# A change to a kernel

A Trainium2 kernel in Tile for eight cores. Each change is traced through the code before it is run; then its result is given, and at the end why.

## The inputs

From the reference program:

~~~python
kernel_name = 'mk_hybrid_d1_jaxref_r8_80ab53'
~~~

The reference program's inputs, by name, type and shape, before any split over the cores:

~~~text
L0_attn_a_x: bfloat16 [2, 1024, 128]
L0_attn_a_Wq: bfloat16 [128, 128]
L0_attn_a_Wk: bfloat16 [128, 128]
L0_attn_a_Wv: bfloat16 [128, 128]
L0_attn_a_Wo: bfloat16 [128, 128]
L0_attn_b_W_in: bfloat16 [128, 136]
L0_attn_b_b_in: bfloat16 [136]
L0_attn_b_W_g: bfloat16 [136, 8]
L0_attn_b_b_g: bfloat16 [8]
L0_attn_b_W_out: bfloat16 [136, 128]
L0_attn_b_b_out: bfloat16 [128]
L0_ffn_gate_w: bfloat16 [16, 128]
L0_ffn_gate_bias: bfloat16 [16]
L0_ffn_gate_proj: bfloat16 [16, 176, 128]
L0_ffn_up_proj: bfloat16 [16, 176, 128]
L0_ffn_down_proj: bfloat16 [16, 128, 176]
L0_ffn_shared_gate_w: bfloat16 [352, 128]
L0_ffn_shared_up_w: bfloat16 [352, 128]
L0_ffn_shared_down_w: bfloat16 [128, 352]
~~~

## The kernel

This version passes the check below.

~~~python
from contextlib import ExitStack
import numpy as np
import ml_dtypes
import concourse.bass as bass
from concourse import mybir
from concourse.libnrt import get_dma_mask_from_physical, logical_to_physical_core_id
F32 = mybir.dt.float32
F16 = mybir.dt.float16
F32R = mybir.dt.float32r
BF16 = mybir.dt.bfloat16
ALU = mybir.AluOpType
ACTF = mybir.ActivationFunctionType
NCH = 22
NC2 = 11
NSH = 3
ISH = 352
UEV = (1, 3, 5, 6)
CWP = ((1, 2, 4, 5), (1, 3))
TLAG = 3
TLH = (5, 2)
DVW = (5, 7, 9, 11, 12)
PMW = (0, 1)
PMH = ()
def input_shard_spec():
    return {"L0_attn_a_x": ("core_a", None, None)}
def _rope_tab(tok):
    fr = 1.0 / 10000.0 ** (np.arange(0, 8, 2, dtype=np.float64) / 8)
    ang = np.asarray(tok, np.float64)[..., None] * fr
    c, s = np.cos(ang), np.sin(ang)
    tab = np.zeros(ang.shape[:-1] + (16,))
    tab[..., 0:8:2] = c
    tab[..., 1:8:2] = c
    tab[..., 8:16:2] = -s
    tab[..., 9:16:2] = s
    return tab.astype(np.float32)
def _consts():
    p = np.arange(128)
    kv = _rope_tab(p[:, None] * 8 + np.arange(8)[None, :]).reshape(128, 128)
    own = np.zeros((8, 128, 40), np.float32)
    for r in range(8):
        q = r % 4
        own[r, :, 0:16] = _rope_tab(q * 256 + p)
        own[r, :, 16:32] = _rope_tab(q * 256 + 128 + p)
        own[r, :, 32 + r] = 1.0
    ident = np.eye(128)
    cen = np.eye(128) - 1.0 / 128
    head = p // 8
    m128 = (head[:, None] == head[None, :]) / 1024.0
    m16 = (head[:, None] == np.arange(16)[None, :]) / 1024.0
    tb = np.broadcast_to(-np.arange(16) * 1e-30, (128, 16))
    perm = np.zeros((128, 2, 2, 128), ml_dtypes.bfloat16)
    for s in range(2):
        tok = 4 * (p % 64) + 2 * s + p // 64
        perm[tok % 128, tok // 128, s, p] = 1.0
    perm = np.ascontiguousarray(perm.reshape(128, 512))
    cb = np.concatenate([ident, cen, m128, m16, tb], 1).astype(ml_dtypes.bfloat16)
    pack = np.concatenate([np.ascontiguousarray(cb).view(np.float32), kv], 1)
    return np.ascontiguousarray(pack), own, perm
def kernel(tc, ins, outs):
    nc = tc.nc
    out = outs[0]
    x = ins["L0_attn_a_x"]
    pack_np, own_np, perm_np = _consts()
    own_d = nc.inline_tensor(own_np.reshape(8 * 128, 40), name="c_own")
    perm_d = nc.inline_tensor(perm_np, name="c_perm")
    pack_d = nc.inline_tensor(pack_np, name="c_pack")
    with (
        nc.allow_low_precision("fp16 activations"),
        nc.allow_non_contiguous_dma("weight layouts"),
        tc.sbuf_pool(name="sb", bufs=1) as sb,
        tc.sbuf_pool(name="wk", bufs=2) as wk,
        tc.psum_pool(name="pw", bufs=6) as pw,
        tc.psum_pool(name="pm", bufs=1) as pm,
        tc.psum_pool(name="py", bufs=1) as py,
    ):
        V, S, G, T = nc.vector, nc.scalar, nc.gpsimd, nc.tensor
        def ps_w(shape, dt=F32):
            return pw.tile(shape, dt, name="w", tag="w")
        def ps_m(shape, dt=F32):
            return pm.tile(shape, dt, name="m", tag="m")
        def ps_y(shape, dt=F32):
            return py.tile(shape, dt, name="y", tag="y")
        out_s = sb.tile([128, 4, 2, 256], BF16, name="out_s")
        ex = sb.tile([8, 8, 2], F32, name="ex")
        S.preload_act_table_set("silu_and_others")
        xa = sb.tile([128, 10, 128], BF16, name="xa")
        xb, xo = xa[:, 0:8, :], xa[:, 8:10, :]
        nc.sync.dma_start(out=xb, in_=x[0].rearrange("(p n) h -> p n h", n=8))
        pid = nc.sync.partition_id()
        r4 = pid % 4
        def load(q, shape, src, nm, dt=BF16):
            t = sb.tile(shape, dt, name=nm)
            q.dma_start(out=t[:], in_=src)
            return t
        w3 = sb.tile([128, 3, 128], BF16, name="w3")
        xT = sb.tile([128, 8, 128], BF16, name="xT")
        xoT = sb.tile([128, 2, 128], BF16, name="xoT")
        pack = load(nc.scalar, [128, 336], pack_d[:, :], "pack", F32)
        nc.scalar.dma_start(out=w3[:, 1, :], in_=ins["L0_attn_a_Wk"][:, :])
        nc.scalar.dma_start(out=w3[:, 2, :], in_=ins["L0_attn_a_Wv"][:, :])
        nc.scalar.dma_start(out=w3[:, 0, :], in_=ins["L0_attn_a_Wq"][:, :])
        own_x = x[0, bass.ds(r4 * 256, 256), :]
        nc.sync.dma_start(out=xo, in_=own_x.rearrange("(s t) h -> t s h", s=2))
        nc.sync.dma_start_transpose(out=xT[:], in_=x[0].rearrange("(p n) h -> p (n h)", n=8))
        nc.sync.dma_start_transpose(out=xoT[:].rearrange("h s t -> h (s t)"), in_=own_x)
        own = load(nc.sync, [128, 40], own_d[bass.ds(pid * 128, 128), :], "own", F32)
        wo = load(nc.gpsimd, [128, 128], ins["L0_attn_a_Wo"][:, :], "wo")
        gw = load(nc.gpsimd, [16, 128], ins["L0_ffn_gate_w"][:, :], "gw")
        gbias = load(nc.gpsimd, [128, 16], ins["L0_ffn_gate_bias"][:].partition_broadcast(128), "gbias")
        gT = sb.tile([128, NCH, 128], BF16, name="gT")
        uT = sb.tile([128, NCH, 128], BF16, name="uT")
        gsT = sb.tile([128, NSH * 128], BF16, name="gsT")
        usT = sb.tile([128, NSH * 128], BF16, name="usT")
        sd_n = sb.tile([128, NSH * 128], BF16, name="sd_n")
        for t in (gsT, usT, sd_n):
            nc.gpsimd.memset(t[:, ISH:], 0.0)
        dn_n = sb.tile([128, 2, 8, 176], BF16, name="dn_n")
        gv = ins["L0_ffn_gate_proj"].rearrange("(a b) i h -> a (b i) h", a=2).rearrange("a (p c) h -> a p (c h)", c=NC2)
        uv = ins["L0_ffn_up_proj"].rearrange("(a b) i h -> a (b i) h", a=2).rearrange("a (p c) h -> a p (c h)", c=NC2)
        dv = ins["L0_ffn_down_proj"].rearrange("(a b) h i -> a h b i", a=2)
        nc.sync.dma_start_transpose(out=gsT[:, 0:ISH], in_=ins["L0_ffn_shared_gate_w"][:, :])
        nc.sync.dma_start_transpose(out=usT[:, 0:ISH], in_=ins["L0_ffn_shared_up_w"][:, :])
        nc.sync.dma_start_transpose(out=gT[:, 0:NC2, :], in_=gv[0])
        nc.sync.dma_start_transpose(out=uT[:, 0:NC2, :], in_=uv[0])
        nc.sync.dma_start_transpose(out=gT[:, NC2:, :], in_=gv[1])
        nc.sync.dma_start_transpose(out=uT[:, NC2:, :], in_=uv[1])
        nc.sync.dma_start(out=sd_n[:, 0:ISH], in_=ins["L0_ffn_shared_down_w"][:, :])
        nc.sync.dma_start(out=dn_n[:, 0], in_=dv[0])
        nc.sync.dma_start(out=dn_n[:, 1], in_=dv[1])
        win = load(nc.sync, [128, 136], ins["L0_attn_b_W_in"][:, :], "win")
        wg = load(nc.sync, [128, 8], ins["L0_attn_b_W_g"][0:128, :], "wg")
        wg8 = load(nc.sync, [8, 8], ins["L0_attn_b_W_g"][128:136, :], "wg8")
        wout = load(nc.sync, [128, 128], ins["L0_attn_b_W_out"][0:128, :], "wout")
        perm = load(nc.sync, [128, 512], perm_d[:, :], "perm")
        wout8 = load(nc.sync, [8, 128], ins["L0_attn_b_W_out"][128:136, :], "wout8")
        bin_c = load(nc.sync, [128, 1], ins["L0_attn_b_b_in"][0:128].unsqueeze(1), "bin_c")
        bin8 = load(nc.sync, [8, 1], ins["L0_attn_b_b_in"][128:136].unsqueeze(1), "bin8")
        bro = sb.tile([128, 144], BF16, name="bro")
        nc.sync.dma_start(out=bro[:, 0:128], in_=ins["L0_attn_b_b_out"][:].partition_broadcast(128))
        nc.sync.dma_start(out=bro[:, 128:136], in_=ins["L0_attn_b_b_g"][:].partition_broadcast(128))
        nc.sync.dma_start(out=bro[:, 136:144], in_=ins["L0_attn_b_b_in"][128:136].partition_broadcast(128))
        cb = pack[:, 0:208].bitcast(BF16)
        tkv = pack[:, 208:336].rearrange("p (n c) -> p n c", n=8)
        ident = cb[:, 0:128]
        cen = cb[:, 128:256]
        m128 = cb[:, 256:384]
        m16 = cb[:, 384:400]
        tb = cb[:, 400:416]
        V.memset(ex[:], 0.0)
        ET = mybir.EngineType
        with tc.manual_schedule(engines={ET.PE, ET.DVE, ET.Activation, ET.Pool}), ExitStack() as stack:
            mhalf = sb.tile([128, 1], F32, name="mhalf")
            V.memset(mhalf[:], -0.5)
            zer = sb.tile([8, 256], F32, name="zer")
            V.memset(zer[:], 0.0)
            s5 = sb.tile([8, 2, 5], F32, name="s5")
            V.memset(s5[:], 0.0)
            wz = sb.tile([128, 512], BF16, name="wz")
            V.memset(wz[:], 0.0)
            def warm(k):
                if k:
                    pdt = ps_w([128, 512])
                    for _ in range(k):
                        T.matmul(pdt[:], lhsT=wz[:, 0:128], rhs=wz[:], start=True, stop=True)
            warm(6)
            g8 = [sb.tile([128, 2, 8], F32, name=f"g8_{i}") for i in range(2)]
            for t in g8:
                V.memset(t[:], -1e30)
            ones32 = sb.tile([1, 128], F32, name="ones32")
            V.memset(ones32[:], 1.0)
            eps32 = sb.tile([1, 32], F32, name="eps32")
            V.memset(eps32[:], 1e-6 / 1024)
            pwc = ps_w([128, 3, 128])
            T.matmul(pwc[:, 1:3, :].rearrange("p a b -> p (a b)"), lhsT=cen, rhs=w3[:, 1:3, :].rearrange("p a b -> p (a b)"), start=True, stop=True)
            T.matmul(pwc[:, 0, :], lhsT=cen, rhs=w3[:, 0, :], start=True, stop=True)
            wkv = sb.tile([128, 3, 128], F16, name="wkv")
            wq = sb.tile([128, 2, 128], F16, name="wq")
            S.copy(out=wkv[:, 0::2, :], in_=pwc[:, 1:3, :])
            S.copy(out=wkv[:, 1, 0::2], in_=pwc[:, 1, 1::2])
            S.copy(out=wkv[:, 1, 1::2], in_=pwc[:, 1, 0::2])
            ident16 = sb.tile([128, 128], F16, name="ident16")
            ident32 = sb.tile([128, 128], F32, name="ident32")
            G.tensor_copy(out=ident16[:], in_=ident)
            G.tensor_copy(out=ident32[:], in_=ident)
            identr = sb.tile([128, 128], F32R, name="identr")
            G.tensor_copy(out=identr[:], in_=ident)
            tk16 = sb.tile([128, 8, 16], F16, name="tk16")
            G.tensor_copy(out=tk16[:], in_=tkv)
            to16 = sb.tile([128, 2, 16], F16, name="to16")
            st = sb.tile([128, 10, 6], F32, name="st")
            for i in range(10):
                V.bn_stats(out=st[:, i, :], in_=xa[:, i, :])
            vd = sb.tile([128, 10], F32, name="vd")
            vm = sb.tile([128, 10], F32, name="vm")
            V.tensor_tensor(vd[:], st[:, :, 1], st[:, :, 4], ALU.subtract)
            V.tensor_tensor(vm[:], st[:, :, 2], st[:, :, 5], ALU.add)
            V.scalar_tensor_tensor(out=vd[:], in0=vd[:], scalar=0.25, in1=vd[:], op0=ALU.mult, op1=ALU.mult)
            V.tensor_scalar(vm[:], vm[:], 1.0 / 128, 1e-5, ALU.mult, ALU.add)
            V.tensor_tensor(vd[:], vm[:], vd[:], ALU.add)
            rsa = sb.tile([128, 10], F32, name="rsa")
            G.tensor_tensor(rsa[:, 8:10], vd[:, 8:10], mhalf[:].to_broadcast([128, 2]), ALU.pow)
            G.tensor_tensor(rsa[:, 0:8], vd[:, 0:8], mhalf[:].to_broadcast([128, 8]), ALU.pow)
            r2 = sb.tile([128, 10], F32, name="r2")
            V.reciprocal(r2[:], vd[:])
            V.tensor_copy(out=wq[:, 0, :], in_=pwc[:, 0, :])
            V.tensor_copy(out=wq[:, 1, 0::2], in_=pwc[:, 0, 1::2])
            V.tensor_copy(out=wq[:, 1, 1::2], in_=pwc[:, 0, 0::2])
            rso = rsa[:, 8:10]
            dT = sb.tile([128, NCH + NSH, 128], BF16, name="dT")
            dp = sb.tile([128, 2, NC2, 128], BF16, name="dp")
            def down_a(a, e=S):
                (e.copy if e is S else e.tensor_copy)(out=dp[:, a], in_=dn_n[:, a].rearrange("h b i -> h (b i)").rearrange("h (p c) -> h c p", c=NC2))
                nc.sync.dma_start_transpose(out=dT[:, a * NC2 : (a + 1) * NC2, :], in_=dp[:, a].rearrange("h c p -> h (c p)"))
            def down_1(k):
                c0, c1 = 2 * k, min(2 * k + 2, NC2)
                S.copy(out=dp[:, 1, c0:c1], in_=dn_n[:, 1].rearrange("h b i -> h (b i)").rearrange("h (p c) -> h c p", c=NC2)[:, c0:c1])
                if k == 5:
                    nc.sync.dma_start_transpose(out=dT[:, NC2 : 2 * NC2, :], in_=dp[:, 1].rearrange("h c p -> h (c p)"))
            def down_s():
                nc.sync.dma_start_transpose(out=dT[:, NCH:, :], in_=sd_n[:])
            gR = sb.tile([128, NCH, 128], F32R, name="gR")
            uR = sb.tile([128, NCH, 128], F32R, name="uR")
            gsR = sb.tile([128, NSH * 128], F32R, name="gsR")
            usR = sb.tile([128, NSH * 128], F32R, name="usR")
            k16 = sb.tile([128, 8, 128], F16, name="k16")
            vk = ps_y([128, 2, 256])[:, 0, 0:129]
            kr = sb.tile([128, 4, 256], F16, name="kr")
            vs = sb.tile([128, 8, 129], F16, name="vs")
            t12 = sb.tile([128, 8, 2, 128], F16, name="t12")
            def k_pair(j):
                pk = ps_w([128, 2, 256])
                for i in range(2):
                    T.matmul(pk[:, i, :], lhsT=xT[:, 2 * j + i, :], rhs=wkv[:, 0:2, :].rearrange("p a b -> p (a b)"), start=True, stop=True)
                return pk
            def rope(eng, dst, src, tab, n):
                for a in range(2):
                    eng.tensor_tensor(
                        dst[:, :, a, :].rearrange("p n (h e) -> p n h e", e=8),
                        src[:, :, 128 * a : 128 * a + 128].rearrange("p n (h e) -> p n h e", e=8),
                        tab[:, :, 8 * a : 8 * a + 8].unsqueeze(2).to_broadcast([128, n, 16, 8]), ALU.mult,
                    )
            def k_direct(j):
                pk = k_pair(j)
                rope(V, t12[:, 2 * j : 2 * j + 2], pk, tkv[:, 2 * j : 2 * j + 2], 2)
            def k_act(j):
                pk = k_pair(j)
                S.copy(out=kr[:, 2 * j : 2 * j + 2, :], in_=pk[:])
            def k_sum(n0, n):
                V.tensor_tensor(k16[:, n0 : n0 + n, :], t12[:, n0 : n0 + n, 0, :], t12[:, n0 : n0 + n, 1, :], ALU.add)
                V.tensor_scalar(k16[:, n0 : n0 + n, :], k16[:, n0 : n0 + n, :], 0.0, None, ALU.max)
            pv = []
            def v_mm(j):
                pv.append(ps_w([128, 4, 128]))
                for i in range(4):
                    T.matmul(pv[j][:, i, :], lhsT=xT[:, 4 * j + i, :], rhs=wkv[:, 2, :], start=True, stop=True)
            k_act(0)
            k_direct(2)
            k_act(1)
            k_direct(3)
            pq = ps_m([128, 2, 256])
            for s in range(2):
                T.matmul(pq[:, s, :], lhsT=xoT[:, s, :], rhs=wq[:].rearrange("p a b -> p (a b)"), start=True, stop=True)
            v_mm(0)
            v_mm(1)
            qkv = sb.tile([128, 2, 256], F16, name="qkv")
            for s in range(2):
                S.activation(qkv[:, s, :], pq[:, s, :], ACTF.Copy, scale=rso[:, s : s + 1])
            q12 = sb.tile([128, 2, 2, 128], F16, name="q12")
            G.tensor_copy(out=to16[:].rearrange("p s c -> p (s c)"), in_=own[:, 0:32])
            rope(G, q12, qkv, to16, 2)
            G.tensor_copy(out=vs[:, :, 128], in_=rsa[:, 0:8])
            G.memset(out_s[:], 0.0)
            gwT = sb.tile([128, 16], F32, name="gwT")
            b2 = sb.tile([128, 16], F32, name="b2")
            def gate_weights():
                pg = ps_m([128, 16], BF16)
                T.transpose(pg[:], gw[:], ident[0:16, 0:16])
                gwt = sb.tile([128, 16], BF16, name="gwt")
                S.copy(out=gwt[:], in_=pg[:])
                pg = ps_m([128, 16])
                T.matmul(pg[:], lhsT=cen, rhs=gwt[:], start=True, stop=True)
                S.copy(out=gwT[:], in_=pg[:])
                G.tensor_scalar(b2[:], gbias[:], 0.5, None, ALU.add)
            gate_weights()
            for n in (4, 5, 6, 7):
                S.activation(vs[:, n, 0:128], pv[n // 4][:, n % 4, :], ACTF.Copy, scale=r2[:, n : n + 1])
            k_sum(4, 4)
            rope(V, t12[:, 0:4], kr, tk16[:, 0:4], 4)
            V.tensor_tensor(vs[:, 0:4, 0:128], pv[0][:], r2[:, 0:4].unsqueeze(2).to_broadcast([128, 4, 128]), ALU.mult)
            k_sum(0, 4)
            NK = (4, 5, 6, 7, 0, 1, 2, 3)
            for j, n in enumerate(NK):
                T.matmul(vk, lhsT=k16[:, n, :], rhs=vs[:, n, :], start=(j == 0), stop=(j == 7))
            pt = ps_m([128, 2, 128])
            for s in range(2):
                for a in range(2):
                    T.matmul(pt[:, s, :], lhsT=q12[:, s, a, :], rhs=ident16[:], start=a == 0, stop=a == 1)
            qT = sb.tile([128, 2, 128], F16, name="qT")
            S.activation(qT[:], pt[:], ACTF.Relu)
            S.copy(out=gR[:, 0:6, :], in_=gT[:, 0:6, :])
            m16s = sb.tile([128, 144], F16, name="m16s")
            V.tensor_scalar(m16s[:, 128:144], m16, vk[:, 128:129], None, ALU.mult)
            V.tensor_tensor(m16s[:, 0:128], vk[:, 0:128], m128, ALU.mult)
            V.tensor_copy(out=gsR[:], in_=gsT[:])
            V.tensor_copy(out=usR[:], in_=usT[:])
            qTf = qT[:].rearrange("p s t -> p (s t)")
            pnT = ps_w([128, 2, 128])
            pn = ps_w([128, 2, 16])
            T.matmul(pn[:], lhsT=ones32[:], rhs=eps32[:], start=True, stop=False)
            for s in range(2):
                T.matmul(pn[:, s, :], lhsT=qT[:, s, :], rhs=m16s[:, 128:144], start=False, stop=s == 1)
            T.matmul(pnT[:].rearrange("p s t -> p (s t)"), lhsT=m16s[:, 0:128], rhs=qTf, start=True, stop=True)
            nT = sb.tile([128, 2, 128], F32, name="nT")
            S.copy(out=nT[:], in_=pnT[:])
            S.copy(out=gR[:, 6:NC2, :], in_=gT[:, 6:NC2, :])
            den = sb.tile([128, 2, 16], F32, name="den")
            V.reciprocal(den[:], pn[:])
            dx = sb.tile([128, 2, 16, 8], F32R, name="dx")
            V.tensor_copy(out=dx[:], in_=den[:].unsqueeze(3).to_broadcast([128, 2, 16, 8]))
            V.tensor_copy(out=uR[:, 0:4, :], in_=uT[:, 0:4, :])
            G.tensor_copy(out=gR[:, NC2:, :], in_=gT[:, NC2:, :])
            S.copy(out=uR[:, 4:NC2, :], in_=uT[:, 4:NC2, :])
            warm(1)
            pd = ps_m([128, 2, 128])
            for s in range(2):
                T.matmul(pd[:, s, :], lhsT=dx[:, s].rearrange("p h e -> p (h e)"), rhs=identr[:], start=True, stop=True)
            atT = sb.tile([128, 2, 128], F16, name="atT")
            V.tensor_tensor(atT[:], nT[:], pd[:], ALU.mult)
            warm(1)
            pa = ps_m([128, 2, 128])
            for s in range(2):
                T.matmul(pa[:, s, :], lhsT=atT[:, s, :], rhs=wo[:], start=True, stop=True)
            warm(1)
            x1 = sb.tile([128, 2, 128], F32, name="x1")
            V.tensor_tensor(x1[:], pa[:], xo, ALU.add)
            wfold = sb.tile([128, 144], F32R, name="wfold")
            brow = sb.tile([128, 144], F32, name="brow")
            def fold_recur():
                woutr = sb.tile([128, 128], F32R, name="woutr")
                S.copy(out=woutr[:], in_=wout[:])
                wgr = sb.tile([128, 8], F32R, name="wgr")
                S.copy(out=wgr[:], in_=wg[:])
                wg8r = sb.tile([8, 8], F32R, name="wg8r")
                S.copy(out=wg8r[:], in_=wg8[:])
                yield
                pwi = ps_y([128, 2, 128])
                T.matmul(pwi[:, 0, :], lhsT=win[:, 0:128], rhs=cen, start=True, stop=True)
                T.matmul(pwi[0:8, 1, :], lhsT=win[:, 128:136], rhs=cen, start=True, stop=True)
                winT = sb.tile([128, 128], F32R, name="winT")
                S.copy(out=winT[:], in_=pwi[:, 0, :])
                winT8 = sb.tile([8, 128], F32R, name="winT8")
                S.copy(out=winT8[:], in_=pwi[0:8, 1, :])
                yield
                pf = ps_y([128, 144])
                T.matmul(pf[:, 0:128], lhsT=winT[:], rhs=woutr[:], start=True, stop=True)
                T.matmul(pf[:, 128:136], lhsT=winT[:], rhs=wgr[:], start=True, stop=False)
                T.matmul(pf[:, 128:136], lhsT=winT8[:], rhs=wg8r[:], start=False, stop=True)
                T.matmul(pf[:, 136:144], lhsT=cen, rhs=win[:, 128:136], start=True, stop=True)
                S.copy(out=wfold[:, 0:136], in_=pf[:, 0:136])
                S.activation(wfold[:, 136:144], pf[:, 136:144], ACTF.Copy, scale=-0.5)
                yield
                binx = sb.tile([128, 128], BF16, name="binx")
                S.copy(out=binx[:], in_=bin_c[:].to_broadcast([128, 128]))
                binx8 = sb.tile([8, 128], BF16, name="binx8")
                S.copy(out=binx8[:], in_=bin8[:].to_broadcast([8, 128]))
                yield
                pb = ps_m([128, 136])
                T.matmul(pb[:, 0:128], lhsT=binx[:], rhs=wout[:], start=True, stop=True)
                T.matmul(pb[:, 128:136], lhsT=binx[:], rhs=wg[:], start=True, stop=False)
                T.matmul(pb[:, 128:136], lhsT=binx8[:], rhs=wg8[:], start=False, stop=True)
                yield
                V.tensor_tensor(brow[:, 0:136], pb[:], bro[:, 0:136], ALU.add)
                G.tensor_scalar(brow[:, 136:144], bro[:, 136:144], -0.5, None, ALU.mult)
                yield
            def rstd2(src, mv):
                st = wk.tile([128, 2, 6], F32, name="lst2", tag="lst2")
                for i in range(2):
                    V.bn_stats(out=st[:, i, :], in_=src[:, i, :])
                for i in range(2):
                    V.bn_aggr(out=mv[:, i, :], in_=st[:, i, :])
            def prep(xin, H, gi, nw):
                n = 2
                g8t = g8[gi]
                mv = wk.tile([128, 2, 2], F32, name="lmv", tag="lmv")
                ve = wk.tile([128, 2], F32, name="lve", tag="lve")
                rstd2(xin, mv)
                V.tensor_scalar(ve[:], mv[:, :, 1], 1e-5, None, ALU.add)
                G.tensor_tensor(ve[:], ve[:], mhalf[:].to_broadcast([128, n]), ALU.pow)
                DT = F32R if gi == 0 else F16
                xn = wk.tile([128, 2, 128], DT, name="xn", tag=f"xn{gi}")
                dg = wk.tile([128, 2, 128], F16, name="dg", tag="dg")
                if gi == 1:
                    for i in range(n):
                        V.tensor_scalar(xn[:, i, :], xin[:, i, :], mv[:, i, 0:1], None, ALU.subtract)
                pt = ps_m([128, n, 128])
                for i in range(n):
                    T.transpose(pt[:, i, :], xin[:, i, :], ident32[:])
                xf = wk.tile([128, n, 128], F32, name="xf", tag="xf")
                S.copy(out=xf[:], in_=pt[:])
                warm(nw)
                yield
                pl = ps_w([128, 2, 16])
                for i in range(n):
                    T.matmul(pl[:, i, :], lhsT=xf[:, i, :], rhs=gwT[:], start=True, stop=True)
                    if gi == 0:
                        warm(1)
                hr = wk.tile([128, 2], F32, name="hr", tag="hr")
                V.tensor_scalar(hr[:], ve[:], 0.5, None, ALU.mult)
                for i in range(n):
                    if gi == 0:
                        V.tensor_scalar(xn[:, i, :], xin[:, i, :], mv[:, i, 0:1], ve[:, i : i + 1], ALU.subtract, ALU.mult)
                    else:
                        V.tensor_scalar(dg[:, i, :], ident16[:], ve[:, i : i + 1], None, ALU.mult)
                warm(2 * gi)
                pt = ps_m([128, 2, 128], F32R if gi == 0 else F32)
                for i in range(n):
                    if gi == 0:
                        T.transpose(pt[:, i, :], xn[:, i, :], identr[:])
                    else:
                        T.matmul(pt[:, i, :], lhsT=xn[:, i, :], rhs=dg[:, i, :], start=True, stop=True)
                t = wk.tile([128, 2, 16], F32, name="t", tag="t")
                for i in range(n):
                    S.activation(t[:, i, :], pl[:, i, :], ACTF.Tanh, scale=hr[:, i : i + 1])
                warm(1 + gi)
                xh = wk.tile([128, n, 128], DT, name="xh", tag=f"xh{gi}")
                if gi == 0:
                    S.copy(out=xh[:], in_=pt[:])
                    H[0]["xw"] = xh[:].rearrange("p s t -> p (s t)")
                else:
                    for i in range(n):
                        S.copy(
                            out=xh[:, i, :].rearrange("h (b p) -> h b p", b=2),
                            in_=pt[:].rearrange("h s t -> h (s t)").rearrange("h (p s b) -> h s b p", s=2, b=2)[:, i],
                        )
                        H[i]["xh"] = xh[:, i, :]
                yield
                sf = wk.tile([128, 2, 16], F32, name="sf", tag="sf")
                V.scalar_tensor_tensor(out=sf[:], in0=t[:], scalar=0.5, in1=b2[:].unsqueeze(1).to_broadcast([128, n, 16]), op0=ALU.mult, op1=ALU.add)
                prs = sf[:].rearrange("p s (g b) -> p (s g) b", b=2)
                hi = wk.tile([128, 2, 4, 2], F32, name="hi", tag="hi")
                V.tensor_tensor(hi[:].rearrange("p s g a -> p (s g a)"), prs[:, :, 0], prs[:, :, 1], ALU.max)
                pp = wk.tile([128, 2, 4, 2], F32, name="pp", tag="pp")
                V.tensor_tensor(pp[:].rearrange("p s g a -> p (s g a)"), prs[:, :, 0], prs[:, :, 1], ALU.add)
                hs = wk.tile([128, 2, 4], F32, name="hs", tag="hs")
                V.tensor_tensor(hs[:], hi[:, :, :, 0], hi[:, :, :, 1], ALU.add)
                pmx = wk.tile([128, 2, 4], F32, name="pmx", tag="pmx")
                V.tensor_tensor(pmx[:], pp[:, :, :, 0], pp[:, :, :, 1], ALU.max)
                s1 = wk.tile([128, 2, 16], F32, name="s1", tag="s1")
                V.tensor_scalar(s1[:], t[:], 1.0, None, ALU.add)
                yield
                V.tensor_tensor(g8t[:, :, 0:4], pmx[:], hs[:], ALU.max)
                v8 = wk.tile([128, 2, 8], F32, name="v8", tag="v8")
                for i in range(n):
                    V.max(out=v8[:, i, :], in_=g8t[:, i, :])
                tm = wk.tile([128, 2, 16], F32, name="tm", tag="tm")
                for i in range(n):
                    V.scalar_tensor_tensor(
                        out=tm[:, i, :].rearrange("p (g a) -> p g a", a=4),
                        in0=g8t[:, i, 0:4].unsqueeze(2).to_broadcast([128, 4, 4]),
                        scalar=v8[:, i, 1:2], in1=sf[:, i, :].rearrange("p (g a) -> p g a", a=4),
                        op0=ALU.is_ge, op1=ALU.mult,
                    )
                yield
                V.tensor_tensor(tm[:], tm[:], tb.unsqueeze(1).to_broadcast([128, n, 16]), ALU.add)
                v8b = wk.tile([128, 2, 8], F32, name="v8b", tag="v8b")
                for i in range(n):
                    V.max(out=v8b[:, i, :], in_=tm[:, i, :])
                sm = wk.tile([128, 2], F32, name="sm", tag="sm")
                if True:
                    ws = wk.tile([128, 2, 16], F32, name="ws", tag="ws")
                    for i in range(n):
                        V.scalar_tensor_tensor(
                            out=ws[:, i], in0=tm[:, i, :], scalar=v8b[:, i, 3:4], in1=s1[:, i, :],
                            op0=ALU.is_ge, op1=ALU.mult, accum_out=sm[:, i : i + 1],
                        )
                    yield
                    V.tensor_scalar(sm[:], sm[:], 2e-20, None, ALU.add)
                    V.reciprocal(sm[:], sm[:])
                    CD, idc = (F32, ident32) if gi == 0 else (F16, ident16)
                    cwf = wk.tile([128, 2, 16, 16], CD, name="cwf", tag=f"cwf{gi}", bufs=1)
                    for i in range(n):
                        V.tensor_scalar(cwf[:, i], ws[:, i, :].unsqueeze(2).to_broadcast([128, 16, 16]), sm[:, i : i + 1], None, ALU.mult)
                    yield
                    if gi == 0:
                        yield
                    pc = ps_m([128, 2, n, 128])
                    for a in range(2):
                        for i in range(n):
                            T.matmul(pc[:, a, i, :], lhsT=cwf[:, i, 8 * a : 8 * a + 8, :].rearrange("p e k -> p (e k)"), rhs=idc[:], start=True, stop=True)
                    cww = wk.tile([128, 2, n, 128], CD, name="cww", tag=f"cww{gi}", bufs=1)
                    if gi == 0:
                        S.copy(out=cww[:], in_=pc[:])
                        H[0]["cww"] = cww[:].rearrange("p a i t -> p a (i t)")
                    else:
                        for i in range(n):
                            S.copy(
                                out=cww[:, :, i, :].rearrange("p a (b q) -> p a b q", b=2),
                                in_=pc[:].rearrange("p a i t -> p a (i t)").rearrange("p a (q s b) -> p s a b q", s=2, b=2)[:, i],
                            )
                            H[i]["cwb"] = cww[:, :, i, :]
                    yield
            GROUPS = [(NCH, NCH + NSH, 128)]
            GROUPS += [(a * NC2 + c, a * NC2 + min(c + 4, NC2), 128) for a in range(2) for c in range(0, NC2, 4)]
            def gl(w, ws, c):
                return w[:, c, :] if c < NCH else ws[:, 128 * (c - NCH) : 128 * (c - NCH + 1)]
            def head(h, gi):
                c0, c1, P = GROUPS[gi]
                n = c1 - c0
                xh = h["xh"]
                pg = ps_w([128, 4, 128])
                pu = ps_w([128, 4, 128])
                for c in range(c0, c1):
                    T.matmul(pg[0:P, c - c0, :], lhsT=gl(gT, gsT, c), rhs=xh, start=True, stop=True)
                for c in range(c0, c1):
                    T.matmul(pu[0:P, c - c0, :], lhsT=gl(uT, usT, c), rhs=xh, start=True, stop=True)
                sg = wk.tile([128, 4, 128], F16, name="sg", tag="sg", bufs=4)
                S.activation(sg[0:P, 0:n, :], pg[0:P, 0:n, :], ACTF.Silu)
                u = pu
                if gi in UEV or (h["i"], gi) in PMH:
                    u = wk.tile([128, 4, 128], F16, name="u16", tag="u16", bufs=4)
                    S.copy(out=u[0:P, 0:n, :], in_=pu[0:P, 0:n, :])
                return u, sg
            def mul(h, gi, u, sg):
                c0, c1, P = GROUPS[gi]
                n = c1 - c0
                ac = wk.tile([128, 4, 128], F16, name="ac", tag="ac", bufs=14)
                E = G if (h["i"], gi) in PMH else V
                E.tensor_tensor(ac[0:P, 0:n, :], u[0:P, 0:n, :], sg[0:P, 0:n, :], ALU.mult)
                return ac
            def weight(h, gi, ac):
                if gi == 0:
                    return
                c0, c1, P = GROUPS[gi]
                E = G if gi in CWP[h["i"]] else V
                cwa = h["cwb"][:, c0 // NC2, :]
                E.tensor_tensor(ac[:, 0 : c1 - c0, :], ac[:, 0 : c1 - c0, :], cwa.unsqueeze(1).to_broadcast([128, c1 - c0, 128]), ALU.mult)
            ybank = {}
            def tail(h, gi, ac):
                c0, c1, P = GROUPS[gi]
                if gi == 0:
                    ybank[h["i"]] = (ps_y if h["i"] == 0 else ps_m)([128, 128])[:]
                y, last = ybank[h["i"]], gi == len(GROUPS) - 1
                h["y"] = y
                if gi == 0:
                    for k in range(2):
                        T.matmul(y, lhsT=perm32[:, k, h["i"], :], rhs=x2[:, k, :], start=k == 0, stop=False)
                for c in range(c0, c1):
                    T.matmul(y, lhsT=ac[0:P, c - c0, :], rhs=dT[0:P, c, :], start=False, stop=last and c == c1 - 1)
            sides = []
            def advance(k=1):
                for _ in range(k):
                    for g in list(sides):
                        try:
                            next(g)
                        except StopIteration:
                            sides.remove(g)
            WG = [(NCH, 2), (NCH + 2, 1)] + [(c, 2) for c in range(0, NCH, 2)]
            def head_w(h, gi):
                c0, n = WG[gi]
                pg = ps_w([128, 2, 256])
                pu = ps_w([128, 2, 256])
                for c in range(n):
                    T.matmul(pg[:, c, :], lhsT=gl(gR, gsR, c0 + c), rhs=h["xw"], start=True, stop=True)
                for c in range(n):
                    T.matmul(pu[:, c, :], lhsT=gl(uR, usR, c0 + c), rhs=h["xw"], start=True, stop=True)
                sg = wk.tile([128, 2, 256], F32, name="sgw", tag="sgw", bufs=6)
                S.activation(sg[:, 0:n], pg[:, 0:n], ACTF.Silu)
                if gi in PMW:
                    u = wk.tile([128, 2, 256], F32, name="uw", tag="uw", bufs=2)
                    S.copy(out=u[:, 0:n], in_=pu[:, 0:n])
                    return u, sg
                return pu, sg
            def mul_w(gi, u, sg):
                c0, n = WG[gi]
                if c0 >= NCH:
                    ac = wk.tile([128, 2, 256], F16, name="acw", tag="acw", bufs=8)
                else:
                    ac = wk.tile([128, 2, 256], F32, name="a32", tag="a32", bufs=8)
                (G if gi in PMW else V).tensor_tensor(ac[:, 0:n], u[:, 0:n], sg[:, 0:n], ALU.mult)
                return ac
            def weight_w(h, gi, ac):
                c0, n = WG[gi]
                if c0 >= NCH:
                    return ac
                E = V if gi in DVW else G
                a0, a1 = c0 // NC2, (c0 + 1) // NC2
                cw = h["cww"] if a0 != a1 else h["cww"][:, a0 : a0 + 1, :].to_broadcast([128, 2, 256])
                o = wk.tile([128, 2, 256], F16, name="acw", tag="acw", bufs=8)
                E.tensor_tensor(o[:], ac[:], cw, ALU.mult)
                return o
            def tail_w(h, gi, ac):
                c0, n = WG[gi]
                if "y" not in h:
                    h["y"] = ps_y([128, 2, 128])
                for c in range(n):
                    for i in range(2):
                        T.matmul(
                            h["y"][:, i, :], lhsT=ac[:, c, 128 * i : 128 * i + 128], rhs=dT[:, c0 + c, :],
                            start=gi == 0 and c == 0 and i == 0, stop=gi == len(WG) - 1 and c == 1 and i == 1,
                        )
            def run_wide(h, k, extra):
                todo = list(range(len(WG)))
                wait_m, wait_w, wait_t = [], [], []
                step = 0
                while todo or wait_m or wait_w or wait_t:
                    extra(step)
                    if todo:
                        while "xw" not in h:
                            advance()
                        gi = todo.pop(0)
                        wait_m.append((step + 1, gi) + head_w(h, gi))
                    if wait_m and wait_m[0][0] <= step:
                        _, gi, u, sg = wait_m.pop(0)
                        wait_w.append((step + 1, gi, mul_w(gi, u, sg)))
                    if not todo and step < len(WG) + 3:
                        warm(1)
                    if not todo:
                        while wait_w and "cww" not in h:
                            advance()
                    m = 0
                    while wait_w and wait_w[0][0] <= step and m < 2 and (wait_w[0][1] < 2 or "cww" in h):
                        _, gi, ac = wait_w.pop(0)
                        wait_t.append((step + TLAG, gi, weight_w(h, gi, ac)))
                        m += 1
                    m = 0
                    while wait_t and wait_t[0][0] <= step and m < 2:
                        _, gi, ac = wait_t.pop(0)
                        tail_w(h, gi, ac)
                        m += 1
                    advance(3 if step == 0 else k)
                    step += 1
            def run_ffn(H, done, k, extra=None):
                todo = [(h, gi) for h in range(len(H)) for gi in range(len(GROUPS))]
                wait_m, wait_w, wait_t = [], [], []
                step = 0
                while todo or wait_m or wait_w or wait_t:
                    if extra:
                        extra(step)
                    if todo:
                        h, gi = todo[0]
                        while "xh" not in H[h]:
                            advance()
                        todo.pop(0)
                        wait_m.append((step + 1, h, gi) + head(H[h], gi))
                        if step < 5:
                            warm(1)
                    if wait_m and wait_m[0][0] <= step:
                        _, h, gi, u, sg = wait_m.pop(0)
                        wait_w.append((step + 1, h, gi, mul(H[h], gi, u, sg)))
                    if not todo:
                        while wait_w and "cwb" not in H[wait_w[0][1]]:
                            advance()
                    m = 0
                    while wait_w and wait_w[0][0] <= step and m < 2 and (wait_w[0][2] == 0 or "cwb" in H[wait_w[0][1]]):
                        _, h, gi, ac = wait_w.pop(0)
                        weight(H[h], gi, ac)
                        wait_t.append((step + TLH[h], h, gi, ac))
                        m += 1
                    m = 0
                    while wait_t and wait_t[0][0] <= step and m < 2:
                        _, h, gi, ac = wait_t.pop(0)
                        tail(H[h], gi, ac)
                        m += 1
                        if gi == len(GROUPS) - 1:
                            done(h)
                    advance(k)
                    step += 1
            x1p = sb.tile([128, 2, 128], F32, name="x1p")
            x2b = sb.tile([128, 2, 128], F32, name="x2b")
            x2 = sb.tile([128, 2, 128], F32, name="x2")
            lp = sb.tile([8, 256, 2], F32, name="lp")
            def recur(y, nw):
                V.tensor_tensor(x1p[:], y, x1[:], ALU.add)
                mv = wk.tile([128, 2, 2], F32, name="rmv", tag="rmv")
                ve = wk.tile([128, 2], F32, name="rve", tag="rve")
                rstd2(x1p, mv)
                V.tensor_scalar(ve[:], mv[:, :, 1], 1e-5, None, ALU.add)
                G.tensor_tensor(ve[:], ve[:], mhalf[:].to_broadcast([128, 2]), ALU.pow)
                xb_ = wk.tile([128, 2, 128], F32, name="xpb", tag="xpb", bufs=1)
                G.tensor_copy(out=perm32[:].rearrange("p i s q -> p (i s q)"), in_=perm[:])
                G.tensor_tensor(xb_[:], x1p[:], brow[:, 0:128].unsqueeze(1).to_broadcast([128, 2, 128]), ALU.add)
                pt = ps_m([128, 2, 128])
                for i in range(2):
                    T.transpose(pt[:, i, :], x1p[:, i, :], ident32[:])
                xr = wk.tile([128, 2, 128], F32R, name="xr", tag="xr", bufs=1)
                S.copy(out=xr[:], in_=pt[:])
                warm(nw)
                pz = ps_w([128, 2, 144])
                for i in range(2):
                    T.matmul(pz[:, i, :], lhsT=xr[:, i, :], rhs=wfold[:], start=True, stop=True)
                warm(nw)
                z = wk.tile([128, 2, 16], F32, name="z", tag="z")
                for i in range(2):
                    V.scalar_tensor_tensor(out=z[:, i, :], in0=pz[:, i, 128:144], scalar=ve[:, i : i + 1], in1=brow[:, 128:144], op0=ALU.mult, op1=ALU.add)
                gb = wk.tile([128, 2, 2, 8], F32, name="gb", tag="gb")
                tg = wk.tile([128, 2, 8], F32, name="tg", tag="tg")
                S.activation(tg[:], z[:, :, 0:8], ACTF.Tanh, scale=0.5)
                V.tensor_scalar(gb[:, :, 0, :], tg[:], 0.5, 0.5, ALU.mult, ALU.add)
                V.scalar_tensor_tensor(out=gb[:, :, 1, :], in0=tg[:], scalar=1.0, in1=z[:, :, 8:16], op0=ALU.subtract, op1=ALU.mult)
                pgt, pbt = ps_m([8, 256]), ps_w([8, 256])
                for j, pt in enumerate((pgt, pbt)):
                    for i in range(2):
                        T.transpose(pt[:, 128 * i : 128 * i + 128], gb[:, i, j, :], ident32[:])
                warm(6)
                bs = wk.tile([8, 256], F32, name="bs", tag="bs")
                V.tensor_tensor_scan(out=lp[:, :, 0], data0=pgt[:], data1=zer[:], initial=1.0, op0=ALU.mult, op1=ALU.add)
                S.copy(out=bs[:], in_=pbt[:])
                V.tensor_tensor_scan(out=lp[:, :, 1], data0=pgt[:], data1=bs[:], initial=0.0, op0=ALU.mult, op1=ALU.add)
                for i in range(2):
                    V.scalar_tensor_tensor(out=x2b[:, i, :], in0=pz[:, i, 0:128], scalar=ve[:, i : i + 1], in1=xb_[:, i, :], op0=ALU.mult, op1=ALU.add)
            def exchange():
                inc = cc.remote_dma_broadcast_einops(ex[:], lp[:, 255, :], remote_sem=cc.sems[0], repeat="R p f -> S p R f")
                lp16 = wk.tile([8, 2, 256], F16, name="lp16", tag="lp16")
                S.copy(out=lp16[:], in_=lp[:].rearrange("p t a -> p a t"))
                pst = ps_m([128, 2, 128])
                for i in range(2):
                    T.matmul(pst[:, i, :], lhsT=lp16[:, 1, 128 * i : 128 * i + 128], rhs=wout8[:], start=i == 0, stop=False)
                warm(2)
                cc.wait_inc(cc.sems[0], inc, acquire=[ex[:]])
                for b in range(2):
                    V.tensor_tensor_scan(
                        out=s5[:, b, 1:5], data0=ex[:, 4 * b : 4 * b + 4, 0], data1=ex[:, 4 * b : 4 * b + 4, 1],
                        initial=0.0, op0=ALU.mult, op1=ALU.add,
                    )
                si = wk.tile([8, 1], F32, name="si", tag="si")
                jk = wk.tile([8, 2, 4], F32, name="jk", tag="jk")
                V.scalar_tensor_tensor(
                    out=jk[:], in0=s5[:, :, 0:4], scalar=1.0,
                    in1=own[0:8, 32:40].rearrange("p (a b) -> p a b", a=2),
                    op0=ALU.mult, op1=ALU.mult, accum_out=si[:],
                )
                w8s = wk.tile([8, 128], F16, name="w8s", tag="w8s")
                V.tensor_scalar(w8s[:], wout8[:], si[:], None, ALU.mult)
                for i in range(2):
                    T.matmul(pst[:, i, :], lhsT=lp16[:, 0, 128 * i : 128 * i + 128], rhs=w8s[:], start=False, stop=i == 1)
                warm(2)
                V.tensor_tensor(x2[:], pst[:], x2b[:], ALU.add)
            o16 = [None, None]
            def send():
                for arm in tc.SwitchCoreId([mybir.EngineType.Pool]):
                    rank = arm.logical % 8
                    base = arm.logical - rank
                    phys = logical_to_physical_core_id(base, arm.node_id_4)
                    mask = get_dma_mask_from_physical(int(arm) % 128, phys)
                    tot = 0
                    for rr in range(8):
                        p2 = logical_to_physical_core_id(base + rr, arm.node_id_4)
                        tot += bin(get_dma_mask_from_physical(p2, phys)).count("1")
                    for i in range(2):
                        for b in range(2):
                            cc.remote_dma(
                                out_s[64 * (rank % 2) : 64 * (rank % 2) + 64, rank // 2, i, 128 * b : 128 * b + 128],
                                o16[i][64 * b : 64 * b + 64, :], remote_sem=cc.sems[1 + i],
                                pid=phys % 8, routing_id=arm.pa.rid, dma_engine_mask=mask,
                            )
                        if rank == 0:
                            cc.wait_inc(cc.sems[1 + i], 2 * tot, acquire=[out_s[:, :, i, :]])
                for i in range(2):
                    ov = out.rearrange("b t h -> (b t) h").rearrange("(r2 q s t) h -> s q r2 (t h)", q=128, s=2, t=2)
                    (nc.scalar if i == 0 else nc.sync).dma_start(out=ov[i], in_=out_s[:, :, i, :])
            F = fold_recur()
            cc = None
            H1 = [{}]
            H2 = [{"i": i, "x": x2[:, i, :]} for i in range(2)]
            P1 = prep(x1, H1, 0, 2)
            next(P1)
            sides.append(P1)
            G.tensor_copy(out=uR[:, NC2:, :], in_=uT[:, NC2:, :])
            down_a(0, G)
            perm32 = sb.tile([128, 2, 2, 128], F32, name="perm32")
            def more_weights(step):
                nonlocal cc
                if step == 0:
                    down_s()
                if step == 3:
                    next(F)
                    next(F)
                if step == 4:
                    next(F)
                if step in (8, 10, 11):
                    next(F)
                if 3 <= step < 9:
                    down_1(step - 3)
                if step == 14:
                    cc = stack.enter_context(tc.collective(replica_groups=[list(range(8))], sems=3, shared_outs=[out_s[:], ex[:]]))
            def done2(h):
                o16[h] = sb.tile([128, 128], BF16, name=f"o16_{h}")
                V.tensor_copy(out=o16[h][:], in_=H2[h]["y"])
            run_wide(H1[0], 1, more_weights)
            advance(20)
            recur(H1[0]["y"][:], 2)
            exchange()
            P2 = prep(x2, H2, 1, 2)
            sides.append(P2)
            run_ffn(H2, done2, 1)
            send()
~~~

## The check

Each version is built for the chip and then run in the instruction-level simulator with its race detector on. The run must end, and the outputs must be finite and agree with the reference within bounds. A version can fail by a data race, a semaphore race, a deadlock, NaN or inf, wrong values, a read of memory that it has not written, or a refusal by the build. The simulator fills memory that was never written with NaN and refuses most reads of bytes that still belong to an earlier tile. Tile gives a tile its slot at its first write; tiles of one tag take their slots in the order in which the code first writes them, while other ready work may be reordered; a deadlock over slots is found when the kernel is built. The race detector takes semaphore waits and drains, with what follows from them, as order. Queue order serves between TensorE's matmuls and transposes, except in the row-tile case below; on another engine it does not order a compute instruction's write after an earlier compute instruction's read, whatever the distance. It also counts as data races, when nothing orders them, two engines on one PSUM bank and 32-partition quadrant, reads included; two matmuls from different row tiles of one tiling mode into one bank and quadrant; and two Pool instructions in which different Q7 cores both read or both write the same 16 partitions, the cores being counted from each operand's start partition. A wait on an engine's compute instruction covers its earlier compute instructions. Most reads of SBUF or PSUM bytes last written under another tensor's name are refused, padding included.

## Change 1, to the kernel above

~~~diff
--- before.py
+++ after.py
@@ -18,7 +18,7 @@
 CWP = ((1, 2, 4, 5), (1, 3))
 TLAG = 3
 TLH = (5, 2)
-DVW = (5, 7, 9, 11, 12)
+DVW = (6, 8, 10, 12)
 PMW = (0, 1)
 PMH = ()
 def input_shard_spec():
@@ -343,7 +343,7 @@
                 wg8r = sb.tile([8, 8], F32R, name="wg8r")
                 S.copy(out=wg8r[:], in_=wg8[:])
                 yield
-                pwi = ps_y([128, 2, 128])
+                pwi = ps_m([128, 2, 128])
                 T.matmul(pwi[:, 0, :], lhsT=win[:, 0:128], rhs=cen, start=True, stop=True)
                 T.matmul(pwi[0:8, 1, :], lhsT=win[:, 128:136], rhs=cen, start=True, stop=True)
                 winT = sb.tile([128, 128], F32R, name="winT")
@@ -351,7 +351,7 @@
                 winT8 = sb.tile([8, 128], F32R, name="winT8")
                 S.copy(out=winT8[:], in_=pwi[0:8, 1, :])
                 yield
-                pf = ps_y([128, 144])
+                pf = ps_m([128, 144])
                 T.matmul(pf[:, 0:128], lhsT=winT[:], rhs=woutr[:], start=True, stop=True)
                 T.matmul(pf[:, 128:136], lhsT=winT[:], rhs=wgr[:], start=True, stop=False)
                 T.matmul(pf[:, 128:136], lhsT=winT8[:], rhs=wg8r[:], start=False, stop=True)
@@ -482,6 +482,7 @@
                         V.tensor_scalar(cwf[:, i], ws[:, i, :].unsqueeze(2).to_broadcast([128, 16, 16]), sm[:, i : i + 1], None, ALU.mult)
                     yield
                     if gi == 0:
+                        yield
                         yield
                     pc = ps_m([128, 2, n, 128])
                     for a in range(2):
@@ -772,12 +773,9 @@
                 nonlocal cc
                 if step == 0:
                     down_s()
-                if step == 3:
+                if step in (6, 7, 8):
                     next(F)
-                    next(F)
-                if step == 4:
-                    next(F)
-                if step in (8, 10, 11):
+                if step in (9, 11, 12):
                     next(F)
                 if 3 <= step < 9:
                     down_1(step - 3)
~~~

### Trace

1. The hunks, in order.
 - `DVW` goes from (5, 7, 9, 11, 12) to (6, 8, 10, 12). It picks Vector or Pool in `weight_w`, with tags `a32` and `acw` and the tile `cww`.
 - `pwi` moves from tag `y` to tag `m` (one PSUM buffer each).
 - `pf` moves likewise.
 - `prep` gains one `yield` for `gi == 0` before `pc`, so `pc` and `cww` come one advance later.
 - `more_weights` calls `next(F)` at steps 6, 7, 8, 9, 11, 12 instead of 3, 3, 4, 8, 10, 11.

2. `DVW` legality. In `E.tensor_tensor(o[:], ac[:], cw, ALU.mult)`, `ac` is an SBUF F32 tile of tag `a32`, `cw` is a view of the SBUF tile `cww`, and `o` is an SBUF F16 tile. The Trainium skill (PSUM) says that GpSimd cannot touch PSUM, and none of these is in PSUM. Groups 5, 7, 9 and 11 move to Pool; 6, 8 and 10 move to Vector. Group 7 has c0 = 2·(7−2) = 10, so a0 = 0 and a1 = 1, and it reads the full [128, 2, 256] `cww`. The shapes agree. All operands start at partition 0, so Q7 core k stays on its own 16 partitions. Legal.

3. The added yield. `next(P1)` before the loop stops at yield 1. At step 0, `while "xw" not in h: advance()` reaches yield 2, with `xw` set. `advance(3)` then takes yields 3 (after `s1`), 4 (after `tm`) and 5 (after `ws`). Step 1 ends at yield 6 (`cwf` written), step 2 at 7, step 3 at the new yield 8. Step 4's closing advance emits `pc` and `cww` and sets `H[0]["cww"]`. Before the change this happened at the end of step 3.

4. Can a weighting read `cww` early, or can the loop stick? Group 2 has its head at step 2 and its mul at step 3, and is due for weighting at step 4. The condition `(wait_w[0][1] < 2 or "cww" in h)` is false then. At step 5 it holds, and `m < 2` lets groups 2 and 3 through. Group 4, multiplied at step 5, is due at 6 and goes then. Group 12 has its head at step 12, mul at 13, weight at 14, tail at 17. No reader precedes the `cww` copy in program order, and Tile puts the dependency on it. No `while` spins, since `cww` is set long before `todo` empties.

5. Slots of `a32` (8). Groups 2, 3 and 4 are live when step 5 begins weighting; group 2 is freed first. Counted in code order, three are in use at most. Slots of `acw` (8): groups 0 and 1 take two at steps 1 and 2, with tails at steps 5 and 6. Groups 2 and 3 are written at step 5, with tails at step 8, where two are permitted. Group 4 is written at 6 with its tail at 9. Group 10 is written at step 12 and needs group 2's slot, released by the tail at 8; group 12 at step 14 needs group 4's, released at 9. Every release is earlier in program order on PE, so no cycle over these slots arises, whichever of Vector and Pool writes.

6. The `F` schedule. `fold_recur` yields six times: after `wg8r`, `winT8`, `wfold`, `binx8`, `pb` and `brow`. The new calls number 3 + 3 = 6, at steps 6, 7, 8, 9, 11 and 12. Each `next` meets a yield, so no StopIteration escapes, and the last section, writing `brow`, runs at step 12. The loop runs through step 17, so all six happen. `recur` reads `wfold` and `brow` only after `run_wide`. The collective is entered at step 14, after the last `F` section.

7. Would the later fold clash with `y`? The first `tail_w` is group 0: mul at 1, weight at 2, tail at 2 + `TLAG` = 5, taking `ps_y` and holding it until `recur` reads it. A `ps_y` tile at step 7 or 8 would wait on that. Both tiles, however, now come from `ps_m`, so tag `y` has `vk` followed by `h["y"]`. The readers of `vk` are the two Vector ops making `m16s`, before `fold_recur` starts. So `h["y"]` gets its slot without a cycle.

8. Tag `m` under the new order. `pc` is written at the end of step 4 and read by `S.copy(out=cww[:], in_=pc[:])` in the same section. P1 ends at the next advance, in step 5. At step 7 `pwi` is written and its two reads, `winT` and `winT8`, are in its own section. At step 8 `pf` is written and both reads follow in that section. At step 11 `pb` is written, and its Vector read is at step 12. Nothing else takes `ps_m` between 11 and 12, as P1 is finished and `warm` and the heads use `w`. The next `m` tile is `recur`'s `pt`. Each lifetime closes before the next tile begins, in program order, on engines held by `manual_schedule`. Question: could PE wait on Scalar, and Scalar on a later PE instruction? `pf` needs `winT` and the release of `pwi`, both Scalar copies placed earlier; those copies need only earlier matmuls. No cycle.

9. PSUM contents. `pwi` is 1 KiB and `pf` 576 bytes per partition, each inside one 2 KiB bank. `pwi[0:8, 1, :]` is written before `winT8` reads precisely that. In `pf`, the start at columns 128:136 clears bits over the bank, but columns 0:128 are already complete; the Trainium skill (PSUM) says that only bits are cleared, not data. The accumulating `winT8` matmul follows directly, before the start at 136:144. Columns 0:144 are all written and read under `pf`.

10. `h["y"]` now follows `vk` in its bank. Group 0's first matmul has `start` true on columns 0:128, clearing the bank's bits. The i == 1 matmul has `start` false, meets clear bits, and overwrites. Stale `vk` data cannot be added, and both halves are written before `recur` reads them.

11. Fold inputs. `wout`, `wg`, `wg8`, `win`, `bin_c`, `bin8` and `bro` are loaded by queued DMAs before the loop. A later reader still carries the dependency. `down_1` keeps steps 3 to 8, so the `dT` transpose is issued at step 8, ahead of group 7's tail at step 12.

12. Weighing. No fault was found on data, slots, bits or semaphores; the exchange and send are untouched. The riskiest new access is `pwi`/`pf` in the single `m` buffer among P1's tiles; it is closed by the `cww` copy of `pc` in step 4 and by the `pwi` and `pf` sections holding their own reads. The forecast is a pass.

Verdict before the run: it passes the check (chance of passing: 94 in 100).

### Result

The version passed the check.

## Why change 1 passed

A near version deadlocked:

~~~text
concourse.bass_interp.DeadlockException: Deadlock detected!
Tile y_535 (needed by I-536, InstMatmult from kernel.py::347) is waiting for a slot of tag 'y' (without tag= or offset=, a tile's tag is its name) of pool 'py' (bufs=1); all of that tag's slots are held by y_530.
If the tiles on a line above must be live at the same time, raise bufs= for their tag or give some of them another tag.
Core 0, ins I-537, InstMatmult from kernel.py::348 deadlocked waiting for instruction I-536, InstMatmult from kernel.py::347 to start in instruction I-537
[cut]
~~~

From that version to this one:

~~~diff
--- before.py
+++ after.py
@@ -344,5 +344,5 @@
                 S.copy(out=wg8r[:], in_=wg8[:])
                 yield
-                pwi = ps_y([128, 2, 128])
+                pwi = ps_m([128, 2, 128])
                 T.matmul(pwi[:, 0, :], lhsT=win[:, 0:128], rhs=cen, start=True, stop=True)
                 T.matmul(pwi[0:8, 1, :], lhsT=win[:, 128:136], rhs=cen, start=True, stop=True)
@@ -352,5 +352,5 @@
                 S.copy(out=winT8[:], in_=pwi[0:8, 1, :])
                 yield
-                pf = ps_y([128, 144])
+                pf = ps_m([128, 144])
                 T.matmul(pf[:, 0:128], lhsT=winT[:], rhs=woutr[:], start=True, stop=True)
                 T.matmul(pf[:, 128:136], lhsT=winT[:], rhs=wgr[:], start=True, stop=False)
@@ -774,5 +774,5 @@
                 if step == 0:
                     down_s()
-                if step in (5, 6, 7):
+                if step in (6, 7, 8):
                     next(F)
                 if step in (9, 11, 12):
~~~

The riskiest place is the slot under `pwi` and `pf`. `pool 'py'` has one buffer. `tail_w` takes it for `h["y"]` when group 0 reaches its tail at step 5, and holds it until `recur` reads the sum after the last tail. The second `next(F)` now runs at step 7, so a fold tile of tag `y` would be first written while `h["y"]` is live. `pwi = ps_m([128, 2, 128])` and `pf = ps_m([128, 144])` put both on tag `m`. That tag is free by then: `S.copy(out=cww[:], in_=pc[:])` reads `pc` in the section issued at the end of step 4, and the fold sections read `pwi` and `pf` themselves.

The near version has `ps_y` in those two lines and runs the second `next(F)` at step 6, which is also after the step 5 tail, so the move to step 7 alone would not have removed the fault. Its message names line 347, the first matmul into `pwi`, and says `y_535` waits for a slot "held by y_530". `y_530` is `h["y"]`: it is the only tile of tag `y` that the code writes between `vk` and `pwi`, and with one buffer it could be written only after `vk` had given up the slot. PE is in order, so the remaining tails, which must finish before that slot is released, queue behind I-536. The message shows I-537 already stuck behind it.

The kernel before the change used `ps_y` safely because its matmuls into `pwi` and `pf` ran at steps 3 and 4, before the step 5 tail. The rule comes from the message and the code: on an engine held in order by `manual_schedule`, the release of a tag's slot must not need work queued behind the instruction that waits for it. Nothing here shows a chip run.

The trace in hindsight. The forecast was right. Step 7 decided it: it puts the first tail at 2 + `TLAG` = 5 and the fold tiles at steps 7 and 8, and states that a `ps_y` tile there would wait on `h["y"]`, which the near version's message confirms. Step 8 closes the other side by following tag `m` from `pc` through `pwi`, `pf` and `pb` to `recur`. The recount agrees: nine yields in `prep` for `gi == 0`, six in `fold_recur`, 13 groups, last tail at step 17. The pass settles, at the build, the slot orders of steps 5 and 8 and, for the simulator, the bank contents of steps 9 and 10. No step rested on left-out lines.

To carry over. When a section that allocates from a one-buffer PSUM tag is moved to a later loop step, find the step at which a long-lived accumulator of that tag is first written, and check that the section does not come after it and before the accumulator's last read.
